# A change to a kernel

A Trainium2 kernel in raw Bass. Each change is traced through the code before it is run; then its result is given, and at the end why.

## The inputs

From the reference program:

~~~python
kernel_name = 'mk_metaformer_d1_conv_nhwc256_r4_6f48cd'
~~~

The reference program's inputs, by name, type and shape:

~~~text
x: float32 [2, 128, 16, 64]
L0_conv_t_norm: float32 [6, 64]
L0_conv_t_Win: float32 [6, 64, 296]
L0_conv_t_cw: float32 [6, 4, 160]
L0_conv_t_cb: float32 [6, 160]
L0_conv_t_dtb: float32 [6, 8]
L0_conv_t_Alog: float32 [6, 8]
L0_conv_t_D: float32 [6, 8]
L0_conv_t_gn: float32 [6, 128]
L0_conv_t_Wout: float32 [6, 128, 64]
L0_conv_b_norm: float32 [6, 64]
L0_conv_b_Win: float32 [6, 64, 296]
L0_conv_b_cw: float32 [6, 4, 160]
L0_conv_b_cb: float32 [6, 160]
L0_conv_b_dtb: float32 [6, 8]
L0_conv_b_Alog: float32 [6, 8]
L0_conv_b_D: float32 [6, 8]
L0_conv_b_gn: float32 [6, 128]
L0_conv_b_Wout: float32 [6, 128, 64]
L0_ffn_gate_w: float32 [64, 16]
L0_ffn_gate_b: float32 [16]
L0_ffn_w1: float32 [16, 64, 128]
L0_ffn_w2: float32 [16, 64, 128]
L0_ffn_w3: float32 [16, 128, 64]
~~~

## The kernel

This version passes the check below. Parts that the changes do not touch are left out, as marked.

~~~python
from contextlib import ExitStack
import concourse.bass as bass
from concourse import mybir
ALU = mybir.AluOpType
ACT = mybir.ActivationFunctionType
AX = mybir.AxisListType
F32 = mybir.dt.float32
BF16 = mybir.dt.bfloat16
P = 128
NBATCH = 2
C = 64
TOK = 2048
NPAIR = TOK // P
NL = 6
DIN = 128
NST = 16
HEADS = 8
HD = DIN // HEADS
DCONV = 4
CONVD = DIN + 2 * NST
PROJ = 2 * DIN + 2 * NST + HEADS
SEQ = (128, 16)
QS = (P // SEQ[0], P // SEQ[1])
BANDS = 16
E = 16
HID = 128
BH = NBATCH * HEADS
PART = 32
NPART = 3
FAR = -30000.0
CK = 512
# ... lines 32 to 38 stand in the diff
W_NA = W_DTB + HEADS
W_ALL = W_NA + HEADS
def build(nc, a, out, n_layers=NL):
    with ExitStack() as ctx:
        def sb(name, shape, dt=F32):
            return ctx.enter_context(nc.sbuf_tensor(name, shape, dt))
        def sem(name):
            return ctx.enter_context(nc.semaphore(name))
        bank = [ctx.enter_context(nc.psum_tensor(f"bank{i}", [P, CK], F32)) for i in range(8)]
        ident = sb("ident", [P, P])
        identb = sb("identb", [P, P], BF16)
        tri = [sb("tri_time", [P, P]), sb("tri_bands", [P, P])]
        mean64 = sb("mean64", [P, P])
        ones3 = sb("ones3", [P, P], BF16)
        head_row = sb("head_row", [P, BH, P], BF16)
# ... lines 54 to 61 stand in the diff
        bcur = [sb(f"bcur{s}", [P, CONVD], BF16) for s in range(2)]
        x_io = [sb("x_time_in", [P, TOK]), sb("x_bands_in", [P, TOK])]
        wide = [(SEQ[s] + DCONV - 1) * QS[s] for s in range(2)]
        h_pad = [sb(f"h_pad{s}", [P, NPAIR, wide[s]]) for s in range(2)]
        slot = [[[sb(f"slot{s}{u}{b}", [P, wide[s]]) for b in range(2)] for u in range(2)] for s in range(2)]
        sq = sb("sq", [P, TOK])
        rstd = sb("rstd", [P, TOK])
        dtv = sb("dtv", [P, NPAIR * BH])
        dta = sb("dta", [P, NPAIR * BH])
        dtl = sb("dtl", [P, NPAIR * BH])
        dt_half = sb("dt_half", [P, NPAIR * BH])
        dta_log = sb("dta_log", [P, NPAIR * BH])
# ... lines 74 to 95 stand in the diff
        s_ld = sem("x_loaded")
        s_wld = sem("weights_loaded")
        s_const = sem("constants_made")
        s_wd = sem("weights_made")
        s_bld = sem("bias_rows_placed")
        s_ln = sem("norm_step")
        s_tp = sem("norm_transposed")
        s_x0 = sem("x0_ready")
# ... lines 104 to 111 left out
        hd_raw = sb("hd_raw", [P, 2, NL, 2, HEADS])
        cb_raw = sb("cb_raw", [2 * NL * CONVD // 16, 16])
        cb_rest = sb("cb_rest", [2 * NL * CONVD // 16, 16])
        cb_part = sb("cb_part", [2 * NL * CONVD // 16, NPART, 16], BF16)
        CBROWS = NL * CONVD // 16
        names = ("t", "b")
# ... lines 118 to 124 stand in the diff
        s_sq, s_ms, s_lnv, s_rstd, s_h = (sem(n) for n in (
            "squares", "mean_squares", "log_var", "rstd_ready", "h_ready"))
        s_dtp, s_v, s_abs, s_e, s_l, s_dt, s_dta, s_cum = (sem(n) for n in (
            "dt_projected", "dt_biased", "dt_abs", "dt_exp", "dt_log1p", "dt_ready", "dta_ready", "cum_ready"))
        s_hi, s_rest, s_mid, s_lo, s_pt, s_ct = (sem(n) for n in (
# ... lines 130 to 141 stand in the diff
        xq = rstd[:, 0:CK]
        zflat = z_all[:].rearrange("p a b c -> p (a b c)")
        sil = [zflat[:, CK * i:CK * (i + 1)] for i in range(2)]
        hid = [zflat[:, CK * (2 + i):CK * (3 + i)] for i in range(3)]
        gate_w = sb("gate_w", [P, NBATCH, E])
# ... lines 147 to 154 left out
        s_out = sem("out_stored")
        s_ew = sem("expert_weights_loaded")
        s_bt2, s_x1, s_gate, s_mix, s_prob = (sem(n) for n in (
            "conv_transposed", "x1_ready", "gate_ready", "mix_step", "prob_exp"))
        s_xq, s_h12, s_sil, s_hid, s_eo, s_acc = (sem(n) for n in (
# ... lines 160 to 164 left out
        def lhs(s, ap, first):
            return ap[:, QS[s] * first:QS[s] * first + P]
        def x_tokens(s, j, n):
            if s == 0:
                return x_io[0][:].rearrange("p (t v) -> p t v", v=P)[:, bass.ds(j, n), :]
            v = x_io[1][:].rearrange("p (v t q) -> p t v q", v=BANDS, q=QS[1])
            return v[:, bass.ds(j, n), :, :]
        def in_tiles(s, ap):
            if s == 0:
                return ap.rearrange("p (t v) -> p t v", v=P)
            return ap.rearrange("p (t v q) -> p t v q", v=BANDS, q=QS[1])
        block = ctx.enter_context(nc.Block())
        @block.sync
        def _(sp):
# ... lines 179 to 181 left out
            for s, nm in enumerate(names):
                for d in range(2):
                    rows = slice(C * d, C * d + C)
                    sp.dma_start(win_raw[rows, s], a[f"{nm}_Win"].rearrange("l c n -> c l n")).then_inc(s_wld, 16)
                    sp.dma_start(small[rows, s, :, 0:1], a[f"{nm}_norm"].rearrange("l (c o) -> c l o", o=1),
                                 allow_slow_non_contiguous=True).then_inc(s_wld, 16)
                    sp.dma_start(cw_raw[rows, s], a[f"{nm}_cw"][:, d, :].partition_broadcast(C)).then_inc(s_wld, 16)
                    sp.dma_start(cw_raw2[rows, s], a[f"{nm}_cw"][:, 2 + d, :].partition_broadcast(C)).then_inc(s_wld, 16)
                sp.dma_start(small[:, s, :, 1:2], a[f"{nm}_gn"].rearrange("l (c o) -> c l o", o=1),
                                 allow_slow_non_contiguous=True).then_inc(s_wld, 16)
                sp.dma_start(wout_raw[:, s], a[f"{nm}_Wout"].rearrange("l c n -> c l n")).then_inc(s_wld, 16)
                sp.dma_start(hd_raw[:, s, :, 0, :], a[f"{nm}_D"].partition_broadcast(P)).then_inc(s_wld, 16)
                sp.dma_start(hd_raw[:, s, :, 1, :], a[f"{nm}_Alog"].partition_broadcast(P)).then_inc(s_wld, 16)
                sp.dma_start(wall[:, :, s, W_DTB:W_DTB + HEADS], a[f"{nm}_dtb"].partition_broadcast(P)).then_inc(s_wld, 16)
                sp.dma_start(cb_raw[CBROWS * s:CBROWS * (s + 1), :],
                             a[f"{nm}_cb"].rearrange("l n -> (l n)").rearrange("(p f) -> p f", f=16)).then_inc(s_wld, 16)
            sp.wait_ge(s_wd, WD_CB)
            sp.wait_ge(s_const, N_CONST)
            brow = ball[:].rearrange("p s l n -> p (s l n)")
            for r in range(NPART):
                sp.dma_start(brow[r:r + 1, :].rearrange("o (p f) -> o p f", f=16),
                             cb_part[:, r, :]).then_inc(s_bld, 16)
            with sp.Fori(0, n_layers) as layer:
                for s in range(2):
                    g = 2 * layer + s
                    def stage_in(m, u, first):
# ... lines 208 to 214 stand in the diff
                            sp.dma_start(slot[s][u][b][C:P, 0:wide[s] - QS[s]], src[:, QS[s]:wide[s]]).then_inc(s_st[u], 16)
                    sp.wait_ge(s_h, NCK * g + 1)
                    stage_in(0, 0, True)
                    stage_in(0, 1, True)
                    with sp.Fori(1, NPAIR // 2) as m:
                        stage_in(m, 0, False)
                        stage_in(m, 1, False)
            sp.wait_ge(s_x, NPAIR * 2 * n_layers)
            sp.wait_ge(s_y, NPAIR * 2 * n_layers)
            for b in range(2):
                rows = slice(C * b, C * b + C)
                sp.dma_start(w1s[rows], a["w1"].rearrange("e c h -> c e h")).then_inc(s_ew, 16)
                sp.dma_start(w2s[rows], a["w2"].rearrange("e c h -> c e h")).then_inc(s_ew, 16)
                sp.dma_start(gate_w[rows, b, :], a["gate_w"]).then_inc(s_ew, 16)
            sp.dma_start(w3s, a["w3"].rearrange("e h c -> h e c")).then_inc(s_ew, 16)
            sp.dma_start(gate_b[:], a["gate_b"].partition_broadcast(P)).then_inc(s_ew, 16)
            sp.wait_ge(s_acc, N_ACC)
# ... lines 232 to 234 left out
            sp.wait_ge(s_out, 16 * NBATCH)
        @block.gpsimd
        def _(pool):
            made = [0]
            def const(ins):
                made[0] += 1
                ins.then_inc(s_const, 1)
                pool.wait_ge(s_const, made[0])
# ... lines 243 to 268 left out
            const(pool.affine_select(out=v, in_=v, compare_op=ALU.is_ge, fill=FAR, base=0,
                                     pattern=[[0, BH], [1, PART], [0, P // PART]], channel_multiplier=-1))
            const(pool.memset(cum_t[:], 0.0))
            v = cum_t[blocks].rearrange("p h (k t) -> p h k t", k=PART)
            const(pool.affine_select(out=v, in_=v, compare_op=ALU.not_equal, fill=1.0, base=0,
                                     pattern=[[0, NPAIR], [-1, PART], [0, P // PART]], channel_multiplier=1))
# ... lines 275 to 281 stand in the diff
                const(pool.memset(h_pad[s][:], 0.0))
            const(pool.memset(gate_w[:], 0.0))
            const(pool.iota(rank[:], pattern=[[-1, E]], base=E, channel_multiplier=0,
                            allow_small_or_imprecise_dtypes=True))
            assert made[0] == N_CONST
            pool.wait_ge(s_wd, WD_ALL)
            pool.wait_ge(s_bld, 16 * NPART)
            with pool.Fori(0, n_layers) as layer:
                for s in range(2):
                    g = 2 * layer + s
                    pool.wait_ge(s_x, NPAIR * g)
                    pool.tensor_copy(wcur[s][:], wall[:, bass.ds(layer, 1), s, :].rearrange("p l n -> p (l n)")
                                     ).then_inc(s_wcur, 1)
                    pool.tensor_copy(bcur[s][:], ball[:, s, bass.ds(layer, 1), :].rearrange("p l n -> p (l n)")
                                     ).then_inc(s_wcur, 1)
                    pool.wait_ge(s_wcur, 2 * g + 2)
# ... lines 298 to 344 stand in the diff
            pe.wait_ge(s_const, N_CONST)
            def to_features(done, tiles, count):
                for j in range(NPAIR):
                    t = pe.transpose(bank[j // 4][:, P * (j % 4):P * (j % 4) + P], tiles(j), ident[:])
# ... lines 349 to 352 left out
            with pe.Fori(0, n_layers) as layer:
                for s in range(2):
# ... lines 355 to 361 left out
                    for j in range(NPAIR):
                        if j % 4 == 0:
                            pe.wait_ge(s_h, NCK * g + j // 4 + 1)
                        mm = pe.matmul(bank[4][:, BH * j:BH * (j + 1)], lhs(s, hcols(s, j), DCONV - 1),
                                       w[:, W_DT:W_DT + BH], start=True, stop=True)
                    mm.then_inc(s_dtp, 1)
# ... lines 368 to 371 left out
                    for i in range(2):
                        ptb = bank[6 + i][:].bitcast(BF16)
                        for k in range(NPAIR // 2):
                            t = pe.transpose(ptb[0:NPART * PART, P * k:P * (k + 1)],
                                             parts[:, NPAIR // 2 * i + k].rearrange("p r h -> p (r h)"), identb[:])
                        t.then_inc(s_pt, 1)
                    def project(m, u, first):
# ... lines 379 to 409 stand in the diff
                        n = NPAIR * g + 2 * m + u
                        b, hh = q // 2, q % 2
                        if not first:
                            pe.wait_ge(s_exp, 4 * n + q - 1)
                        o = bank[2 + hh]
                        tile = cum_t[:, bass.ds(2 * m + u, 1), :].rearrange("p o t -> p (o t)")
                        h0 = HEADS * b + 4 * hh
                        pe.matmul(o[:], tile, head_neg[:, h0:h0 + 4, :].rearrange("p h t -> p (h t)"),
                                  start=True, stop=False, skip_group_check=True)
                        for h in range(4):
                            mm = pe.matmul(o[:, P * h:P * (h + 1)], head_row[:, h0 + h, :], tile,
                                           start=False, stop=(h == 3), skip_group_check=True)
# ... lines 422 to 453 stand in the diff
                        pr2 = (m - 1, u)
                        has_next = j is None or j + 1 < NPAIR
                        here = j is None or 0 <= j < NPAIR
                        if has_next:
                            project(*nxt, j is not None and j + 1 < 1)
# ... lines 459 to 465 stand in the diff
                        if has_next:
                            turn_bc(*nxt, j is not None and j + 1 < 1)
                        if here:
                            decays(m, u, 2, False)
# ... lines 470 to 477 stand in the diff
                        step(j // 2, j % 2, j)
                    with pe.Fori(1, NPAIR // 2 - 1) as m:
                        step(m, 0)
                        step(m, 1)
                    for j in range(NPAIR - 2, NPAIR + 2):
                        step(j // 2, j % 2, j)
            pe.wait_ge(s_x, NPAIR * 2 * n_layers)
            to_features(s_bt2, lambda j: x_io[0][:, P * j:P * j + P], 0)
            pe.wait_ge(s_x1, NCK)
# ... lines 487 to 489 left out
            for j in range(NPAIR):
                if j % 4 == 0:
                    pe.wait_ge(s_x0, NCK + j // 4 + 1)
                mm = pe.matmul(bank[4][:, NBATCH * E * j:NBATCH * E * (j + 1)], x_io[1][:, P * j:P * j + P],
                               gate_w[:].rearrange("p b e -> p (b e)"), start=True, stop=True)
            mm.then_inc(s_gate, 1)
            pe.wait_ge(s_mix, MIX_STEPS)
            with pe.Fori(0, NCK) as q:
                base = NSTEP * q
                def expert_in(i):
# ... lines 500 to 504 left out
                    rows = slice(C * b, C * b + C)
# ... lines 506 to 508 left out
                def expert_out(i):
# ... lines 510 to 513 left out
                    for t in range(4):
                        mm = pe.matmul(bank[6 + i % 2][:, C * t:C * (t + 1)], hid[i % 3][:, P * t:P * (t + 1)],
                                       w3s[:, e, :], start=True, stop=True)
                    mm.then_inc(s_eo, 1)
# ... lines 518 to 524 left out
        def _(act):
            def norm_scalar(k, eps):
                act.wait_ge(s_ln, LN_STEPS * k + 3)
                act.activation(x_io[1][:], sq[:], ACT.Square).then_inc(s_ln, 1)
                act.wait_ge(s_ln, LN_STEPS * k + 5)
                act.activation(stat2[:], stat2[:], ACT.Ln, bias=eps[:], scale=1.0 / C).then_inc(s_ln, 1)
                act.wait_ge(s_ln, LN_STEPS * k + 6)
                act.activation(stat2[:], stat2[:], ACT.Exp, scale=-0.5).then_inc(s_ln, 1)
            act.wait_ge(s_const, N_CONST)
# ... lines 534 to 536 left out
            with act.Fori(0, n_layers) as layer:
                for s in range(2):
                    g = 2 * layer + s
                    act.wait_ge(s_x0, NCK)
                    act.wait_ge(s_x, NPAIR * g)
                    for c in range(NCK):
                        act.activation(in_tiles(s, sq[:, CK * c:CK * (c + 1)]), x_tokens(s, 4 * c, 4),
                                       ACT.Square).then_inc(s_sq, 1)
                    for c in range(NCK):
                        act.wait_ge(s_ms, NCK * g + c + 1)
                        act.activation(rstd[:, CK * c:CK * (c + 1)], bank[c][:], ACT.Ln,
                                       bias=eps6[:]).then_inc(s_lnv, 1)
                    for c in range(NCK):
                        act.wait_ge(s_lnv, NCK * g + c + 1)
                        r = rstd[:, CK * c:CK * (c + 1)]
                        act.activation(r, r, ACT.Exp, scale=-0.5).then_inc(s_rstd, 1)
# ... lines 553 to 555 left out
                    act.activation(dta[:], dta[:], ACT.Exp, scale=-1.0).then_inc(s_e, 1)
                    act.wait_ge(s_e, g + 1)
                    act.activation(dtl[:], dta[:], ACT.Ln, bias=1.0).then_inc(s_l, 1)
                    act.wait_ge(s_cum, g + 1)
                    act.activation(parts[:, :, 0, 0:BH],
                                   bank[5][:, 0:NPAIR * BH].rearrange("p (j k) -> p j k", k=BH),
                                   ACT.Copy).then_inc(s_hi, 1)
                    act.wait_ge(s_pt, 2 * g + 1)
                    act.activation(cum_t[0:NPART * PART, 0:NPAIR // 2, :].rearrange("p j t -> p (j t)"),
                                   bank[6][:].bitcast(BF16)[0:NPART * PART, :], ACT.Copy).then_inc(s_ct, 1)
                    def tanh(m, u, first):
# ... lines 567 to 580 stand in the diff
                        if not first:
# ... lines 582 to 601 stand in the diff
                        pr2 = (m - 1, u)
                        has_next = j is None or j + 1 < NPAIR
                        here = j is None or 0 <= j < NPAIR
# ... lines 605 to 611 stand in the diff
                        if has_next:
                            copy_bc(*nxt)
                        if here:
# ... lines 615 to 621 stand in the diff
                        step(m, 0)
                        step(m, 1)
                    for j in range(NPAIR - 2, NPAIR + 2):
                        step(j // 2, j % 2, j)
            norm_scalar(1, eps5)
            act.wait_ge(s_mix, 3)
            act.activation(prob, prob, ACT.Exp).then_inc(s_prob, 1)
            act.wait_ge(s_x0, 2 * NCK)
            act.wait_ge(s_mix, MIX_STEPS)
            with act.Fori(0, NCK) as q:
                base = NSTEP * q
                act.wait_ge(s_acc, base)
                act.activation(xq, x_io[1][:, bass.ds(CK * q, CK)], ACT.Copy).then_inc(s_xq, 1)
                for i in range(NSTEP):
# ... lines 636 to 638 left out
                    act.activation(sil[i % 2], bank[2 * (i % 3)][:], ACT.Silu).then_inc(s_sil, 1)
        @block.vector
        def _(dve):
# ... lines 642 to 646 left out
            def norm_vector(k):
                dve.tensor_reduce(stat[:], xi, AX.X, ALU.add).then_inc(s_ln, 1)
                dve.wait_ge(s_ln, LN_STEPS * k + 1)
                dve.tensor_scalar(stat[:], stat[:], 1.0 / C, None, ALU.mult).then_inc(s_ln, 1)
                dve.wait_ge(s_ln, LN_STEPS * k + 2)
                dve.tensor_tensor(tm, xi, spread(stat[:], C), ALU.subtract).then_inc(s_ln, 1)
                dve.wait_ge(s_ln, LN_STEPS * k + 4)
                dve.tensor_reduce(stat2[:], sq2, AX.X, ALU.add).then_inc(s_ln, 1)
                dve.wait_ge(s_ln, LN_STEPS * k + 7)
                dve.tensor_tensor(tm, tm, spread(stat2[:], C), ALU.mult).then_inc(s_ln, 1)
            def from_banks(k, dst):
                for c in range(NCK):
                    dve.wait_ge(s_tp, NCK * k + c + 1)
                    dve.tensor_copy(dst[:, CK * c:CK * (c + 1)], bank[c][:]).then_inc(s_x0, 1)
            dve.wait_ge(s_const, N_CONST)
            dve.wait_ge(s_wld, 16 * N_WDMA)
            made = [0]
            def link(ins):
                made[0] += 1
                ins.then_inc(s_wd, 1)
# ... lines 667 to 695 left out
            dve.wait_ge(s_ld, 16 * NBATCH)
            norm_vector(0)
            from_banks(0, x_io[0])
            with dve.Fori(0, n_layers) as layer:
                for s in range(2):
                    g = 2 * layer + s
                    w = wcur[s]
                    for c in range(NCK):
# ... lines 704 to 707 left out
                        dve.tensor_tensor(h, x_tokens(s, 4 * c, 4), in_tiles(s, rstd[:, CK * c:CK * (c + 1)]),
                                          ALU.mult).then_inc(s_h, 1)
# ... lines 710 to 716 left out
                    dve.tensor_tensor(heads(dtv), heads(bank[4]), per_head(W_DTB), ALU.add).then_inc(s_v, 1)
                    dve.wait_ge(s_l, g + 1)
                    dve.scalar_tensor_tensor(out=dtl[:], in0=dtv[:], scalar=0.0, in1=dtl[:], op0=ALU.max,
                                             op1=ALU.add).then_inc(s_dt, 1)
                    dve.wait_ge(s_dt, 2 * g + 1)
                    dve.tensor_tensor(heads(dta_log), heads(dtl), per_head(W_NA), ALU.mult).then_inc(s_dta, 1)
                    dve.tensor_scalar(dt_half[:], dtl[:], 0.5, None, ALU.mult).then_inc(s_dt, 1)
# ... lines 724 to 726 left out
                    dve.tensor_tensor(r3, cum, parts[:, :, 0, 0:BH], ALU.subtract).then_inc(s_rest, 1)
                    dve.wait_ge(s_rest, g + 1)
                    dve.tensor_copy(parts[:, :, 1, 0:BH], r3).then_inc(s_mid, 1)
                    dve.wait_ge(s_mid, g + 1)
                    dve.tensor_tensor(parts[:, :, 2, 0:BH], r3, parts[:, :, 1, 0:BH], ALU.subtract).then_inc(s_lo, 1)
                    dve.wait_ge(s_pt, 2 * g + 2)
                    dve.tensor_copy(cum_t[0:NPART * PART, NPAIR // 2:, :].rearrange("p j t -> p (j t)"),
                                    bank[7][:].bitcast(BF16)[0:NPART * PART, :]).then_inc(s_ct, 1)
                    def gates(m, u, first):
# ... lines 736 to 756 stand in the diff
                    def weigh(m, u, q):
                        n, b, hh = NPAIR * g + 2 * m + u, q // 2, q % 2
                        dve.wait_ge(s_exp, 4 * n + q + 1)
                        if q == 0:
                            dve.wait_ge(s_gm, n + 1)
                        e = em[u][:, b, 4 * hh:4 * hh + 4, :]
                        dve.scalar_tensor_tensor(out=e, in0=e, scalar=1.0,
                                                 in1=gm[u][:, b:b + 1, :].to_broadcast([P, 4, P]),
                                                 op0=ALU.min, op1=ALU.mult).then_inc(s_m, 1)
# ... lines 766 to 788 stand in the diff
                        has_next = j is None or j + 1 < NPAIR
                        here = j is None or 0 <= j < NPAIR
                        if has_next:
                            gates(*nxt, j is not None and j + 1 < 2)
                        if j is None or 1 <= j <= NPAIR:
                            gate_y(*prv, j is not None and j - 1 < 2)
                        if here:
                            for q in range(4):
                                weigh(m, u, q)
# ... lines 798 to 804 stand in the diff
                        step(m, 0)
                        step(m, 1)
                    for j in range(NPAIR - 2, NPAIR + 2):
                        step(j // 2, j % 2, j)
            for c in range(NCK):
                dve.wait_ge(s_bt2, c + 1)
                v = x_in[:].rearrange("p j b c -> p (j b c)")[:, CK * c:CK * (c + 1)]
                dve.tensor_tensor(v, bank[c][:], v, ALU.add).then_inc(s_x1, 1)
# ... lines 813 to 816 left out
            def mixed(ins):
                made2[0] += 1
                ins.then_inc(s_mix, 1)
# ... lines 820 to 848 left out
            with dve.Fori(0, NCK) as q:
                base = NSTEP * q
                def hidden(i):
# ... lines 852 to 854 left out
                    dve.tensor_tensor(hid[i % 3], sil[i % 2], bank[2 * (i % 3) + 1][:], ALU.mult).then_inc(s_hid, 1)
                def accumulate(i):
# ... lines 857 to 860 left out
                    for t in range(4):
                        v = x_in[:, bass.ds(4 * q + t, 1), b, :].rearrange("p o c -> p (o c)")
                        ins = dve.scalar_tensor_tensor(
# ... lines 864 to 866 left out
                    ins.then_inc(s_acc, 1)
# ... lines 868 to 891 left out
~~~

## The check

Each version is built for the chip and then run in the instruction-level simulator with its race detector on. The run must end, and the outputs must be finite and agree with the reference within bounds. A version can fail by a data race, a semaphore race, a deadlock, NaN or inf, wrong values, a read of memory that it has not written, or a refusal by the build. The simulator fills memory that was never written with NaN and refuses most reads of bytes that still belong to an earlier tile.

## Change 1, to the kernel above

~~~diff
--- before.py
+++ after.py
@@ -32,7 +32,8 @@
 NCK = TOK // CK
 W_C0 = 0
 W_C1 = W_C0 + CONVD
-W_DT = W_C1 + CONVD + DIN
+W_Z = W_C1 + CONVD
+W_DT = W_Z + DIN
 W_OUT = W_DT + BH
 W_D = W_OUT + C
 W_DTB = W_D + DIN
@@ -54,8 +55,8 @@
         head_neg = sb("head_neg", [P, BH, P], BF16)
         eps6 = sb("eps6", [P, 1])
         eps5 = sb("eps5", [P, 1])
-        eps2 = sb("eps2", [P, NBATCH])
-        mhalf = sb("mhalf", [P, NBATCH])
+        mhalf = sb("mhalf", [P, P])
+        ones64 = sb("ones64", [P, C])
         wall = sb("wall", [P, NL, 2, W_ALL])
         ball = sb("ball", [P, 2, NL, CONVD], BF16)
         wcur = [sb(f"wcur{s}", [P, W_ALL]) for s in range(2)]
@@ -74,22 +75,21 @@
         rest = sb("rest", [P, NPAIR * BH])
         parts = sb("parts", [P, NPAIR, NPART, PART], BF16)
         cum_t = sb("cum_t", [P, NPAIR, P], BF16)
-        th = sb("th", [P, NBATCH, CONVD + DIN])
+        th = sb("th", [P, NBATCH, CONVD])
+        thz = sb("thz", [P, NBATCH, P])
         xbc = [sb(f"xbc{u}", [P, NBATCH, CONVD]) for u in range(2)]
-        z_all = sb("z_all", [P, NPAIR, NBATCH, DIN])
-        bct = [sb(f"bct{u}", [NST, NBATCH, 2, P]) for u in range(2)]
+        z_all = sb("z_all", [P, NPAIR, NBATCH, P])
+        bt = [sb(f"bt{u}", [2 * PART, P]) for u in range(2)]
+        ct = [sb(f"ct{u}", [2 * PART, P]) for u in range(2)]
         gm = [sb(f"gm{u}", [P, NBATCH, P]) for u in range(2)]
         em = [sb(f"em{u}", [P, NBATCH, HEADS, P]) for u in range(2)]
-        xdt = [sb(f"xdt{u}", [P, NBATCH, DIN]) for u in range(2)]
+        xdt = [sb(f"xdt{u}", [P, NBATCH, HEADS // 2, 2, 2 * HD]) for u in range(2)]
         xd = [sb(f"xd{u}", [P, NBATCH, DIN]) for u in range(2)]
-        yd = sb("yd", [P, NBATCH, DIN])
-        yg = [sb(f"yg{u}", [P, NBATCH, DIN]) for u in range(2)]
-        ysq = sb("ysq", [P, DIN])
-        ss = [sb(f"ss{u}", [P, NBATCH]) for u in range(2)]
-        var = sb("var", [P, NBATCH])
-        rr = sb("rr", [P, NBATCH])
-        yr = [sb(f"yr{u}", [P, NBATCH, DIN]) for u in range(2)]
-        yt = sb("yt", [P, NBATCH, P])
+        yg = [sb(f"yg{u}", [P, NBATCH, P]) for u in range(2)]
+        ysq = [sb(f"ysq{u}", [P, NBATCH, P]) for u in range(2)]
+        var = [sb(f"var{u}", [P, P]) for u in range(2)]
+        rr = [sb(f"rr{u}", [P, P]) for u in range(2)]
+        on = [sb(f"on{u}", [P, P]) for u in range(2)]
         x_in = sb("x_in", [P, NPAIR, NBATCH, C])
         stat = sb("stat", [P, NPAIR * NBATCH])
         stat2 = sb("stat2", [P, NPAIR * NBATCH])
@@ -118,7 +118,7 @@
         N_WDMA = 28
         WD_CB = 4
         WD_ALL = 34
-        N_CONST = 49
+        N_CONST = 51
         LN_STEPS = 8
         MIX_STEPS = 24
         s_ea = sem("exp_a_log")
@@ -130,12 +130,13 @@
             "cum_hi", "cum_rest", "cum_mid", "cum_lo", "parts_transposed", "cum_t_ready"))
         s_wcur = sem("current_weights")
         s_st = [sem("slot0_staged"), sem("slot1_staged")]
-        s_proj, s_th, s_xbc, s_z, s_bt, s_btc, s_g, s_gm = (sem(n) for n in (
-            "projected", "tanh_done", "xbc_ready", "z_ready", "bc_transposed", "bc_copied", "g_ready", "gm_ready"))
-        s_seg, s_exp, s_m, s_xdt, s_xd, s_y, s_yd, s_yg = (sem(n) for n in (
-            "seg_ready", "exp_done", "m_ready", "xdt_ready", "xd_ready", "y_ready", "y_plus_d", "y_gated"))
-        s_ss, s_var, s_rr, s_yr, s_yt, s_ytc, s_o, s_x = (sem(n) for n in (
-            "ss_ready", "var_ready", "r_ready", "y_normed", "y_transposed", "yt_copied", "o_ready", "x_updated"))
+        s_proj, s_zp, s_th, s_thz, s_xbc, s_z, s_bt, s_btc, s_g, s_gm = (sem(n) for n in (
+            "projected", "z_projected", "tanh_done", "tanh_z_done", "xbc_ready", "z_ready", "bc_transposed",
+            "bc_copied", "g_ready", "gm_ready"))
+        s_seg, s_exp, s_m, s_xdt, s_xd, s_y, s_yg = (sem(n) for n in (
+            "seg_ready", "exp_done", "m_ready", "xdt_ready", "xd_ready", "y_ready", "y_gated"))
+        s_ysq, s_o, s_ss, s_var, s_rr, s_on, s_x = (sem(n) for n in (
+            "y_squared", "o_ready", "ss_ready", "var_ready", "r_ready", "o_normed", "x_updated"))
         w1s = em[0][:].rearrange("p a b c -> p (a b c)").rearrange("p (e h) -> p e h", e=E)
         w2s = em[1][:].rearrange("p a b c -> p (a b c)").rearrange("p (e h) -> p e h", e=E)
         w3s = h_pad[0][:].rearrange("p j v -> p (j v)")[:, 0:E * C].rearrange("p (e c) -> p e c", e=E)
@@ -208,7 +209,7 @@
                         j = 2 * m + u
                         if not first:
                             sp.wait_ge(s_h, NCK * (g + 1))
-                            sp.wait_ge(s_proj, NPAIR * g + j - 1)
+                            sp.wait_ge(s_zp, NPAIR * g + j - 1)
                         for b in range(2):
                             src = hcols(s, j)[C * b:C * b + C, :]
                             sp.dma_start(slot[s][u][b][0:C, :], src).then_inc(s_st[u], 16)
@@ -275,7 +276,9 @@
             const(pool.memset(eps6[:], 1e-6))
             const(pool.memset(eps5[:], 1e-5))
             const(pool.memset(mhalf[:], -0.5))
-            const(pool.memset(eps2[:], 1e-6))
+            const(pool.memset(ones64[:], 1.0))
+            for u in range(2):
+                const(pool.memset(xdt[u][:], 0.0))
             const(pool.memset(ball[:], 0.0))
             const(pool.memset(parts[:], 0.0))
             for s in range(2):
@@ -298,47 +301,50 @@
                     pool.wait_ge(s_dt, 2 * g + 2)
                     def x_dt(m, u, first):
                         j, n = 2 * m + u, NPAIR * g + 2 * m + u
-                        pool.wait_ge(s_xbc, 2 * n + 2)
+                        pool.wait_ge(s_xbc, n + 1)
                         if not first:
                             pool.wait_ge(s_y, n - 1)
-                        xs = xbc[u][:, :, 0:DIN]
+                        for b in range(NBATCH):
+                            for r in range(2):
+                                ins = pool.tensor_tensor(
+                                    out=xdt[u][:, b, :, r, HD * r:HD * (r + 1)],
+                                    in0=xbc[u][:, b, 0:DIN].rearrange("p (k r d) -> p k r d", r=2, d=HD)[:, :, r, :],
+                                    in1=dt_half[:, bass.ds(BH * j, BH)].rearrange(
+                                        "p (b k r) -> p b k r", b=NBATCH, r=2)[:, b, :, r:r + 1]
+                                        .to_broadcast([P, HEADS // 2, HD]),
+                                    op=ALU.mult)
+                        ins.then_inc(s_xdt, 1)
                         pool.tensor_tensor(
-                            out=xdt[u][:].rearrange("p b (h d) -> p b h d", h=HEADS),
-                            in0=xs.rearrange("p b (h d) -> p b h d", h=HEADS),
-                            in1=dt_half[:, bass.ds(BH * j, BH)].rearrange("p (b h o) -> p b h o", b=NBATCH, o=1)
-                                .to_broadcast([P, NBATCH, HEADS, HD]),
-                            op=ALU.mult).then_inc(s_xdt, 1)
-                        if not first:
-                            pool.wait_ge(s_yd, n - 1)
-                        pool.tensor_tensor(
-                            out=xd[u][:], in0=xs,
+                            out=xd[u][:], in0=xbc[u][:, :, 0:DIN],
                             in1=wcur[s][:, W_D:W_D + DIN].rearrange("p (o d) -> p o d", o=1)
                                 .to_broadcast([P, NBATCH, DIN]),
                             op=ALU.mult).then_inc(s_xd, 1)
                     def norm(m, u, first):
-                        n = NPAIR * g + 2 * m + u
-                        pool.wait_ge(s_ss, 2 * n + 2)
-                        pool.tensor_tensor(out=var[:], in0=ss[u][:], in1=eps2[:], op=ALU.add).then_inc(s_var, 1)
+                        n, j = NPAIR * g + 2 * m + u, 2 * m + u
                         pool.wait_ge(s_var, n + 1)
-                        pool.tensor_tensor(out=rr[:], in0=var[:], in1=mhalf[:], op=ALU.pow).then_inc(s_rr, 1)
-                        pool.wait_ge(s_rr, n + 1)
-                        if not first:
-                            pool.wait_ge(s_yt, n - 1)
-                        pool.tensor_tensor(
-                            out=yr[u][:], in0=yg[u][:],
-                            in1=rr[:].rearrange("p (b o) -> p b o", o=1).to_broadcast([P, NBATCH, DIN]),
-                            op=ALU.mult).then_inc(s_yr, 1)
+                        if not first:
+                            pool.wait_ge(s_on, n - 1)
+                        pool.tensor_tensor(out=rr[u][:], in0=var[u][:], in1=mhalf[:], op=ALU.pow).then_inc(s_rr, 1)
+                    def add_x(m, u):
+                        n, j = NPAIR * g + 2 * m + u, 2 * m + u
+                        pool.wait_ge(s_on, n + 1)
+                        o = x_io[1 - s][:].rearrange("p (t v) -> p t v", v=P)[:, bass.ds(j, 1), :]
+                        if s == 1:
+                            o = o.rearrange("p t (q v) -> p t v q", v=SEQ[1])
+                        pool.tensor_tensor(out=o, in0=in_tiles(s, on[u][:]), in1=x_tokens(s, j, 1),
+                                           op=ALU.add).then_inc(s_x, 1)
                     def step(m, u, j=None):
                         if j is None or j + 1 < NPAIR:
                             x_dt(m + (u + 1) // 2, (u + 1) % 2, j is not None and j + 1 < 2)
-                        if j is None or j >= 1:
-                            norm(m + (u - 1) // 2, (u - 1) % 2, j is not None and j - 1 < 2)
+                        if j is None or j >= 2:
+                            norm(m - 1, u, j is not None and j - 2 < 2)
+                            add_x(m - 1, u)
                     for j in range(-1, 2):
                         step(j // 2, j % 2, j)
                     with pool.Fori(1, NPAIR // 2 - 1) as m:
                         step(m, 0)
                         step(m, 1)
-                    for j in range(NPAIR - 2, NPAIR + 1):
+                    for j in range(NPAIR - 2, NPAIR + 2):
                         step(j // 2, j % 2, j)
         @block.tensor
         def _(pe):
@@ -379,31 +385,39 @@
                         n = NPAIR * g + 2 * m + u
                         pe.wait_ge(s_st[u], 64 * ((NPAIR // 2) * g + m + 1))
                         if not first:
+                            pe.wait_ge(s_xbc, n)
+                        for b in range(2):
+                            src = slot[s][u][b][:]
+                            o = bank[0][:, CONVD * b:CONVD * (b + 1)]
+                            pe.matmul(o, ones3[:], bcur[s][:], start=True, stop=False, skip_group_check=True)
+                            pe.matmul(o, lhs(s, src, 0), w[:, W_C0:W_C0 + CONVD], start=False,
+                                      stop=False, skip_group_check=True)
+                            mm = pe.matmul(o, lhs(s, src, 2), w[:, W_C1:W_C1 + CONVD],
+                                           start=False, stop=True, skip_group_check=True)
+                        mm.then_inc(s_proj, 1)
+                        if not first:
                             pe.wait_ge(s_z, n)
                         for b in range(2):
-                            src = slot[s][u][b][:]
-                            o = bank[b]
-                            pe.matmul(o[:, 0:CONVD], ones3[:], bcur[s][:], start=True, stop=False,
-                                      skip_group_check=True)
-                            pe.matmul(o[:, 0:CONVD], lhs(s, src, 0), w[:, W_C0:W_C0 + CONVD], start=False,
-                                      stop=False, skip_group_check=True)
-                            mm = pe.matmul(o[:, 0:CONVD + DIN], lhs(s, src, 2), w[:, W_C1:W_C1 + CONVD + DIN],
-                                           start=False, stop=True, skip_group_check=True)
-                        mm.then_inc(s_proj, 1)
+                            mm = pe.matmul(bank[1][:, P * b:P * (b + 1)], w[C:P, W_Z:W_Z + DIN],
+                                           lhs(s, slot[s][u][b][C:P], 2), start=True, stop=True)
+                        mm.then_inc(s_zp, 1)
                     def turn_bc(m, u, first):
                         n = NPAIR * g + 2 * m + u
-                        pe.wait_ge(s_xbc, 2 * n + 2)
+                        pe.wait_ge(s_xbc, n + 1)
                         if not first:
                             pe.wait_ge(s_gm, n)
-                        for b in range(2):
-                            for k in range(2):
-                                t = pe.transpose(bank[4][0:NST, (2 * b + k) * P:(2 * b + k + 1) * P],
-                                                 xbc[u][:, b, DIN + NST * k:DIN + NST * (k + 1)], ident[:])
+                        for k in range(2):
+                            for b in range(2):
+                                row = PART * (2 * k + b)
+                                t = pe.matmul(bank[4][row:row + NST, 0:P],
+                                              xbc[u][:, b, DIN + NST * k:DIN + NST * (k + 1)], ident[:],
+                                              start=True, stop=True)
                         t.then_inc(s_bt, 1)
                     def b_dot_c(m, u):
-                        pe.wait_ge(s_btc, NPAIR * g + 2 * m + u + 1)
+                        pe.wait_ge(s_btc, 2 * (NPAIR * g + 2 * m + u) + 2)
                         for b in range(2):
-                            mm = pe.matmul(bank[4][:, P * b:P * (b + 1)], bct[u][:, b, 0, :], bct[u][:, b, 1, :],
+                            rows = slice(PART * b, PART * b + NST)
+                            mm = pe.matmul(bank[4][:, P * (1 + b):P * (2 + b)], bt[u][rows, :], ct[u][rows, :],
                                            start=True, stop=True)
                         mm.then_inc(s_g, 1)
                     def decays(m, u, q, first):
@@ -422,32 +436,35 @@
                         mm.then_inc(s_seg, 1)
                     def mix_states(m, u, first):
                         n = NPAIR * g + 2 * m + u
-                        pe.wait_ge(s_m, 4 * n + 4)
-                        pe.wait_ge(s_xdt, n + 1)
-                        if not first:
-                            pe.wait_ge(s_yd, n)
+                        pe.wait_ge(s_xd, n + 1)
+                        if not first:
+                            pe.wait_ge(s_yg, n)
                         for b in range(2):
-                            for h in range(HEADS):
-                                mm = pe.matmul(bank[5][:, DIN * b + HD * h:DIN * b + HD * (h + 1)], em[u][:, b, h, :],
-                                               xdt[u][:, b, HD * h:HD * (h + 1)], start=True, stop=True)
+                            pe.matmul(bank[5][:, P * b:P * (b + 1)], xd[u][:, b, :], ident[:], start=True,
+                                      stop=False, skip_group_check=True)
+                            pe.wait_ge(s_m, 4 * n + 2 * b + 2)
+                            for r in range(2):
+                                for k in range(HEADS // 2):
+                                    mm = pe.matmul(bank[5][PART * k:PART * (k + 1), P * b:P * (b + 1)],
+                                                   xdt[u][:, b, k, r, :], em[u][:, b, 2 * k + r, :],
+                                                   start=False, stop=(r == 1), skip_group_check=True)
                         mm.then_inc(s_y, 1)
-                    def turn_y(m, u, first):
-                        n = NPAIR * g + 2 * m + u
-                        pe.wait_ge(s_yr, n + 1)
-                        if not first:
-                            pe.wait_ge(s_ytc, n)
-                        for b in range(2):
-                            t = pe.transpose(bank[6][:, P * b:P * (b + 1)], yr[u][:, b, :], ident[:])
-                        t.then_inc(s_yt, 1)
                     def project_out(m, u, first):
                         n = NPAIR * g + 2 * m + u
-                        pe.wait_ge(s_ytc, n + 1)
-                        if not first:
-                            pe.wait_ge(s_x, n)
+                        pe.wait_ge(s_yg, n + 1)
+                        if not first:
+                            pe.wait_ge(s_on, n)
                         for b in range(2):
-                            mm = pe.matmul(bank[7][C * b:C * (b + 1), 0:P], w[:, W_OUT:W_OUT + C], yt[:, b, :],
+                            mm = pe.matmul(bank[6][C * b:C * (b + 1), 0:P], w[:, W_OUT:W_OUT + C], yg[u][:, b, :],
                                            start=True, stop=True)
                         mm.then_inc(s_o, 1)
+                        pe.wait_ge(s_ysq, n + 1)
+                        if not first:
+                            pe.wait_ge(s_var, n)
+                        for b in range(2):
+                            mm = pe.matmul(bank[7][C * b:C * (b + 1), 0:P], ones64[:], ysq[u][:, b, :],
+                                           start=True, stop=True)
+                        mm.then_inc(s_ss, 1)
                     def step(m, u, j=None):
                         nxt = (m + (u + 1) // 2, (u + 1) % 2)
                         prv = (m + (u - 1) // 2, (u - 1) % 2)
@@ -459,7 +476,7 @@
                         if j is None or 1 <= j <= NPAIR:
                             mix_states(*prv, j is not None and j - 1 < 1)
                         if j is None or j >= 2:
-                            turn_y(*pr2, j is not None and j - 2 < 1)
+                            project_out(*pr2, j is not None and j - 2 < 1)
                         if here:
                             decays(m, u, 0, j == 0)
                             decays(m, u, 1, j == 0)
@@ -470,8 +487,6 @@
                             decays(m, u, 3, False)
                         if has_next:
                             b_dot_c(*nxt)
-                        if j is None or j >= 2:
-                            project_out(*pr2, j is not None and j - 2 < 1)
                     step(-1, 1, -1)
                     pe.wait_ge(s_ct, 2 * (g + 1))
                     for j in range(2):
@@ -567,14 +582,18 @@
                         n = NPAIR * g + 2 * m + u
                         act.wait_ge(s_proj, n + 1)
                         if not first:
+                            act.wait_ge(s_xbc, n)
+                        act.activation(th[:].rearrange("p b c -> p (b c)"), bank[0][:, 0:NBATCH * CONVD], ACT.Tanh,
+                                       scale=0.5).then_inc(s_th, 1)
+                        act.wait_ge(s_zp, n + 1)
+                        if not first:
                             act.wait_ge(s_z, n)
-                        for b in range(2):
-                            act.activation(th[:, b, :], bank[b][:, 0:CONVD + DIN], ACT.Tanh,
-                                           scale=0.5).then_inc(s_th, 1)
+                        act.activation(thz[:].rearrange("p b c -> p (b c)"), bank[1][:, 0:NBATCH * P], ACT.Tanh,
+                                       scale=0.5).then_inc(s_thz, 1)
                     def copy_bc(m, u):
                         act.wait_ge(s_bt, NPAIR * g + 2 * m + u + 1)
-                        act.activation(bct[u][:].rearrange("p b k t -> p (b k t)"), bank[4][0:NST, :],
-                                       ACT.Copy).then_inc(s_btc, 1)
+                        act.activation(bt[u][:], bank[4][0:2 * PART, 0:P], ACT.Copy).then_inc(s_btc, 1)
+                        act.activation(ct[u][:], bank[4][2 * PART:P, 0:P], ACT.Copy).then_inc(s_btc, 1)
                     def exps(m, u, q, first):
                         n = NPAIR * g + 2 * m + u
                         act.wait_ge(s_seg, 4 * n + q + 1)
@@ -582,20 +601,18 @@
                             act.wait_ge(s_y, n - 1)
                         act.activation(em[u][:, q // 2, 4 * (q % 2):4 * (q % 2) + 4, :].rearrange("p h t -> p (h t)"),
                                        bank[2 + q % 2][:], ACT.Exp).then_inc(s_exp, 1)
-                    def squares(m, u):
+                    def squares(m, u, first):
                         n = NPAIR * g + 2 * m + u
                         act.wait_ge(s_yg, n + 1)
-                        for b in range(2):
-                            act.wait_ge(s_ss, 2 * n + b)
-                            act.activation(ysq[:], yg[u][:, b, :], ACT.Square, scale=0.5 * DIN ** -0.5,
-                                           accum_out=ss[u][:, b:b + 1]).then_inc(s_ss, 1)
-                    def copy_yt(m, u, first):
+                        if not first:
+                            act.wait_ge(s_ss, n - 1)
+                        act.activation(ysq[u][:], yg[u][:], ACT.Square, scale=0.5 * DIN ** -0.5).then_inc(s_ysq, 1)
+                    def add_eps(m, u, first):
                         n = NPAIR * g + 2 * m + u
-                        act.wait_ge(s_yt, n + 1)
-                        if not first:
-                            act.wait_ge(s_o, n)
-                        act.activation(yt[:].rearrange("p b t -> p (b t)"), bank[6][:, 0:2 * P],
-                                       ACT.Copy).then_inc(s_ytc, 1)
+                        act.wait_ge(s_ss, n + 1)
+                        if not first:
+                            act.wait_ge(s_rr, n - 1)
+                        act.activation(var[u][:], bank[7][:, 0:P], ACT.Identity, bias=eps6[:]).then_inc(s_var, 1)
                     def step(m, u, j=None):
                         nxt = (m + (u + 1) // 2, (u + 1) % 2)
                         prv = (m + (u - 1) // 2, (u - 1) % 2)
@@ -605,7 +622,7 @@
                         if has_next:
                             tanh(*nxt, j is not None and j + 1 < 1)
                         if j is None or j >= 2:
-                            copy_yt(*pr2, j is not None and j - 2 < 1)
+                            add_eps(*pr2, j is not None and j - 2 < 2)
                         if here:
                             exps(m, u, 0, j is not None and j < 2)
                             exps(m, u, 1, j is not None and j < 2)
@@ -615,7 +632,7 @@
                             exps(m, u, 2, j is not None and j < 2)
                             exps(m, u, 3, j is not None and j < 2)
                         if j is None or 1 <= j <= NPAIR:
-                            squares(*prv)
+                            squares(*prv, j is not None and j - 1 < 2)
                     for j in range(-1, 2):
                         step(j // 2, j % 2, j)
                     with act.Fori(1, NPAIR // 2 - 1) as m:
@@ -736,21 +753,19 @@
                         n, j = NPAIR * g + 2 * m + u, 2 * m + u
                         if not first:
                             dve.wait_ge(s_xd, n - 1)
-                        for b in range(2):
-                            dve.wait_ge(s_th, 2 * n + b + 1)
-                            dve.scalar_tensor_tensor(out=xbc[u][:, b, :], in0=th[:, b, 0:CONVD], scalar=1.0,
-                                                     in1=bank[b][:, 0:CONVD], op0=ALU.add, op1=ALU.mult
-                                                     ).then_inc(s_xbc, 1)
-                        for b in range(2):
-                            ins = dve.scalar_tensor_tensor(
-                                out=z_all[:, bass.ds(j, 1), b, :].rearrange("p o d -> p (o d)"),
-                                in0=th[:, b, CONVD:], scalar=1.0, in1=bank[b][:, CONVD:CONVD + DIN],
-                                op0=ALU.add, op1=ALU.mult)
-                            if b == 1:
-                                ins.then_inc(s_z, 1)
+                        dve.wait_ge(s_th, n + 1)
+                        dve.scalar_tensor_tensor(
+                            out=xbc[u][:].rearrange("p b c -> p (b c)"), in0=th[:].rearrange("p b c -> p (b c)"),
+                            scalar=1.0, in1=bank[0][:, 0:NBATCH * CONVD], op0=ALU.add, op1=ALU.mult
+                            ).then_inc(s_xbc, 1)
+                        dve.wait_ge(s_thz, n + 1)
+                        dve.scalar_tensor_tensor(
+                            out=z_all[:, bass.ds(j, 1), :, :].rearrange("p o b t -> p (o b t)"),
+                            in0=thz[:].rearrange("p b t -> p (b t)"), scalar=1.0, in1=bank[1][:, 0:NBATCH * P],
+                            op0=ALU.add, op1=ALU.mult).then_inc(s_z, 1)
                     def mask(m, u):
                         dve.wait_ge(s_g, NPAIR * g + 2 * m + u + 1)
-                        dve.scalar_tensor_tensor(out=gm[u][:], in0=bank[4][:, 0:2 * P].rearrange("p (b t) -> p b t", b=2),
+                        dve.scalar_tensor_tensor(out=gm[u][:], in0=bank[4][:, P:3 * P].rearrange("p (b t) -> p b t", b=2),
                                                  scalar=0.25,
                                                  in1=tri[s][:].rearrange("p (o t) -> p o t", o=1).to_broadcast([P, 2, P]),
                                                  op0=ALU.mult, op1=ALU.mult).then_inc(s_gm, 1)
@@ -766,23 +781,19 @@
                     def gate_y(m, u, first):
                         n, j = NPAIR * g + 2 * m + u, 2 * m + u
                         dve.wait_ge(s_y, n + 1)
-                        dve.wait_ge(s_xd, n + 1)
-                        dve.tensor_tensor(yd[:], bank[5][:, 0:2 * DIN].rearrange("p (b d) -> p b d", b=2), xd[u][:],
-                                          ALU.add).then_inc(s_yd, 1)
-                        dve.wait_ge(s_yd, n + 1)
                         dve.wait_ge(s_z, n + 1)
                         if not first:
-                            dve.wait_ge(s_yr, n - 1)
-                        dve.tensor_tensor(yg[u][:], yd[:], z_all[:, bass.ds(j, 1), :, :].rearrange("p o b d -> p (o b) d"),
+                            dve.wait_ge(s_ss, n - 1)
+                        dve.tensor_tensor(yg[u][:], bank[5][:, 0:2 * P].rearrange("p (b t) -> p b t", b=2),
+                                          z_all[:, bass.ds(j, 1), :, :].rearrange("p o b t -> p (o b) t"),
                                           ALU.mult).then_inc(s_yg, 1)
-                    def add_x(m, u):
-                        n, j = NPAIR * g + 2 * m + u, 2 * m + u
+                    def norm_out(m, u, first):
+                        n = NPAIR * g + 2 * m + u
                         dve.wait_ge(s_o, n + 1)
-                        o = x_io[1 - s][:].rearrange("p (t v) -> p t v", v=P)[:, bass.ds(j, 1), :]
-                        if s == 1:
-                            o = o.rearrange("p t (q v) -> p t v q", v=SEQ[1])
-                        d = in_tiles(s, bank[7][:, 0:P])
-                        dve.tensor_tensor(o, d, x_tokens(s, j, 1), ALU.add).then_inc(s_x, 1)
+                        dve.wait_ge(s_rr, n + 1)
+                        if not first:
+                            dve.wait_ge(s_x, n - 1)
+                        dve.tensor_tensor(on[u][:], bank[6][:, 0:P], rr[u][:], ALU.mult).then_inc(s_on, 1)
                     def step(m, u, j=None):
                         nxt = (m + (u + 1) // 2, (u + 1) % 2)
                         prv = (m + (u - 1) // 2, (u - 1) % 2)
@@ -798,7 +809,7 @@
                         if has_next:
                             mask(*nxt)
                         if j is None or j >= 2:
-                            add_x(m - 1, u)
+                            norm_out(m - 1, u, j is not None and j - 2 < 2)
                     for j in range(-1, 2):
                         step(j // 2, j % 2, j)
                     with dve.Fori(1, NPAIR // 2 - 1) as m:
~~~

### Trace

1. The diff in order.
   - Constants: `W_Z` is named. `W_DT` keeps its value.
   - Buffers: `mhalf` becomes [P,P], and `ones64`, `thz`, `bt`/`ct`, `on` are added. `xdt` becomes a padded [P,2,4,2,32]. `ysq`/`var`/`rr` are doubled. `yd`, `ss`, `yr`, `yt`, `eps2` go.
   - `N_CONST` goes from 49 to 51. Semaphores `s_zp`, `s_thz`, `s_ysq`, `s_on` arrive; `s_yd`, `s_yr`, `s_yt`, `s_ytc` leave.
   - SP: the slot guard is now `s_zp`.
   - Pool: four `xdt` writes, `xd`, `rr`, and `add_x`, which now increments `s_x`.
   - PE: z goes to bank 1 transposed, B/C to bank 4 rows 0/32/64/96, y transposed to bank 5, output to bank 6, sums of squares to bank 7.
   - ACT: one tanh per bank, two copies of bank 4, wide squares, `add_eps`.
   - DVE: wide gates, mask on columns P:3P, `gate_y`, `norm_out`.

2. Constants. `eps2` gives -1, `ones64` +1, the two `xdt` memsets +2: 49 + 2 = 51, matching `N_CONST`. Both halves of every 32-wide `xdt` block are zeroed before PE starts, since PE waits `s_const`. Only `HD*r:HD*(r+1)` is rewritten, so the other half stays zero.

3. Space. Per partition: `mhalf` +504, `ones64` +256, `th`+`thz` 0, `bt`/`ct` against `bct` -2048, `xdt` +2048, `ysq` +1536, `var`/`rr` about +2032, `on` +1024, `yd`/`yr`/`yt` -4096. Growth is near 1 KiB; the total cannot be formed.

4. z projection. `w[C:P, W_Z:W_Z + DIN]` with `lhs(s, slot[s][u][b][C:P], 2)` has K=64 at partition 64 on both operands. Slot rows C:P hold the source shifted by `QS[s]`, so offset 2 there is tap 3, the current token. Do the z weights sit only in rows C:P? The lines that fill `wall` are left out; an unconvolved z needs the current tap, which is that half. Output is [channel, token] in bank 1, 256 columns. Bank 0 holds 2×160 = 320 columns; b=1's start clears bits after b=0's group is finished.

5. Guards on banks 0 and 1. PE waits `s_xbc` n and `s_z` n before overwriting; DVE's `s_xbc` and `s_z` follow its reads, which follow ACT's `s_th` and `s_thz`. `th` and `thz` use the same counts. SP waits `s_zp` ≥ 16g+j-1, that is tile j-2 fully read, because `s_zp` follows both uses of the slot.

6. Bank 4. `turn_bc` writes 16 rows at 0, 32, 64, 96; `copy_bc` reads all 128 rows of columns 0:128. Are rows 16:32 unwritten? The dt projection `bank[4][:, BH * j:BH * (j + 1)]`, j to 15, wrote columns 0:256 on all 128 partitions earlier in the group. The bytes are finite leftovers, and `rows = slice(PART * b, PART * b + NST)` never consumes them. `b_dot_c` waits `2n+2`, both copies. `turn_bc` next waits `s_gm` n, after the mask read P:3P.

7. Row tiles in `b_dot_c`. b=0 contracts at partitions 0:16 and b=1 at 32:48, both into bank 4 with nothing between them. The Trainium skill says, on PSUM, that two matmuls from different row tiles into one bank and quadrant can collide on the chip. The columns are disjoint and one engine issues them in order; MATMULs complete in program order. No bytes overlap, so whether a check reports this depends on it modelling row-tile concurrency. It stays a moderate risk.

8. Bank 5. `xd.T @ ident` with start=True covers all four quadrants and sets their bits in 128 columns. The eight start=False matmuls per b then add at `PART*k`. Head 2k+r, channel d lands on 32k+16r+d, the original channel. b=1's start clears the bank's bits after b=0's sums are complete. `s_m` ≥ 4n+2 then 4n+4 matches weigh's q order. PE waits `s_xd`, which the pool posts after the four `xdt` writes; each Q7 core works in order, so they are covered. The removed `s_yd` guard on `xd` is replaced by `s_y` n-1, posted after PE's read.

9. Output path. `yg[u]` is rewritten after `s_ss` n-1, which follows both the `s_o` matmuls and the `ysq` read. `var` waits `s_rr`, `rr` waits `s_on`, `on` waits `s_x`, all n-1 for depth two. Bank 6 waits `s_on` n, bank 7 waits `s_var` n. The first uses in a group come after `s_ct` 2(g+1), which covers the parts copies from banks 6 and 7. The pool touches only SBUF here: `rr`, `var`, `mhalf`, `on`, `x_io`. Scaling after the output matmul is algebraically equal, since rr depends only on the token and b.

10. Deadlock over step j. PE: project j+1, mix j-1, project_out j-2 (needs `s_ysq` of j-2, made in ACT step j-1 from `gate_y` in DVE step j-1). ACT: tanh j+1, `add_eps` j-2 (needs PE's `s_ss` of step j), exps. Pool: x_dt j+1, norm j-2, add_x j-2, which waits for DVE's `norm_out` at the end of step j. `norm_out` needs `s_rr` only, posted before that wait. No cycle. The last step, j = 17, serves tile 15 on all four engines.

11. First loop trip. Steps -1..1 are peeled, so j=2 runs inside `Fori` with first=False. In layer 0, s=0, `add_eps`, the pool's `norm` and `norm_out` have n=0 and wait for `n - 1` = -1. Is that ever met? A signed comparison passes at once; an unsigned one would never pass. The Trainium skill does not say how a negative target is treated. The old code's waits bottomed out at 0, so this is new. With the plain reading of "greater or equal", 0 ≥ -1 holds.

12. Group change. ACT and the pool wait `s_x` 16g; `s_x` now comes from the pool after `s_on`, hence after PE's and DVE's work on that tile. DVE gets there through rstd. The final `s_x` of 192 still arrives, 16 per group over 12 groups.

13. Weighing. No certain fault was found. The riskiest new access is `copy_bc`'s full-height read of bank 4, closed by the dt projection's 256 columns. The residual risks are the -1 waits, which would hang, and the two row tiles in one bank. The forecast is a pass, with a hang as the runner-up.

Verdict before the run: it passes the check (chance of passing: 66 in 100).

### Result

The version failed with a data race.

~~~text
PsumBankConflict: PSUM bank conflict (core 0): PE WRITE(bank4) and the earlier PE WRITE(bank4) both use PSUM bank 4, partitions 0-31, and nothing orders them: the earlier instruction is PE instruction #66 and engine PE is only synchronized with PE instructions through #65. PSUM collision: two Tensor Engine matmuls from different row tiles (stationary operands at SBUF partitions 0 and 32, tiling mode 32x128) write the same PSUM bank quadrant (partitions 0-127 and 0-127) without ordering. The PE array runs different row tiles of one tiling mode concurrently; on trn2 this is NRT error 1004 (PSUM_COLLISION) at 4 or more fp32 columns per matmul and silently wrong sums at 1-2 columns.
Prior Instruction I-1031 :  PE Matmult wait:S[bc_copied]>=R[PE_tmp_1028] out=[dt.float32@bank4_set+128:[[512, 128], [1, 128]]] in=[dt.float32@ct0_set:[[128, 16], [1, 128]], dt.float32@bt0_set:[[128, 16], [1, 128]]] start_tensor_calc=True stop_tensor_calc=True tile_size=(32, 128) tile_position=(0, 0) 
Current Instruction I-1032 :  PE Matmult out=[dt.float32@bank4_set+256:[[512, 128], [1, 128]]] in=[dt.float32@ct0_set+4096:[[128, 16], [1, 128]], dt.float32@bt0_set+4096:[[128, 16], [1, 128]]] start_tensor_calc=True stop_tensor_calc=True tile_size=(32, 128) tile_position=(32, 0)  update:S[g_ready]++1
~~~

## Trying a fix

Step 7 found this fault: I-1031 and I-1032 are `b_dot_c`'s b=0 and b=1, at row tiles 0 and 32, both writing bank 4. Queue order leaves #66 unordered after its predecessor, so in this patch b=1 waits for b=0's own completion increment.

~~~diff
--- before.py
+++ after.py
@@ -415,10 +415,12 @@
                         t.then_inc(s_bt, 1)
                     def b_dot_c(m, u):
-                        pe.wait_ge(s_btc, 2 * (NPAIR * g + 2 * m + u) + 2)
+                        n = NPAIR * g + 2 * m + u
+                        pe.wait_ge(s_btc, 2 * n + 2)
                         for b in range(2):
                             rows = slice(PART * b, PART * b + NST)
-                            mm = pe.matmul(bank[4][:, P * (1 + b):P * (2 + b)], bt[u][rows, :], ct[u][rows, :],
-                                           start=True, stop=True)
-                        mm.then_inc(s_g, 1)
+                            if b == 1:
+                                pe.wait_ge(s_g, 2 * n + 1)
+                            pe.matmul(bank[4][:, P * (1 + b):P * (2 + b)], bt[u][rows, :], ct[u][rows, :],
+                                      start=True, stop=True).then_inc(s_g, 1)
                     def decays(m, u, q, first):
                         n = NPAIR * g + 2 * m + u
@@ -765,5 +767,5 @@
                             op0=ALU.add, op1=ALU.mult).then_inc(s_z, 1)
                     def mask(m, u):
-                        dve.wait_ge(s_g, NPAIR * g + 2 * m + u + 1)
+                        dve.wait_ge(s_g, 2 * (NPAIR * g + 2 * m + u) + 2)
                         dve.scalar_tensor_tensor(out=gm[u][:], in0=bank[4][:, P:3 * P].rearrange("p (b t) -> p b t", b=2),
                                                  scalar=0.25,
~~~

The wait at 2n+1 holds b=1 until b=0 has landed, and `mask` counts both products at 2n+2. The next tile's products follow `s_gm`, so consecutive tiles stay ordered. No other printed pair of one tiling mode shares a bank from two row tiles: the z products both start at partition 64. No space is added. The waits whose target is -1 in the first loop trip have not yet been reached and remain the main risk. Chance of passing: 77 in 100.

The patched version stopped with an error in the simulator.

~~~text
ValueError: sem-ge-reg wait on semaphore #152 (r_ready) compares with register Activation_tmp_2936 = -1, which the hardware reads as unsigned 4294967295. A wait value must be between 0 and 2147483647.
~~~

### A second try, on top of the first

The first fault is gone: the run now stops at a wait that the bank conflict hid. Semaphore #152, `r_ready`, is `s_rr`, and the -1 is ACT's `n - 1` in `add_eps`. Steps -1 to 1 are peeled, so j=2 is the first trip of `Fori(1, ...)`. There j is None, `first` is False, and m=1, u=0, g=0 give n=0. The flags `j - 2 < 2` exempt tiles 0 and 1, but no peeled step reaches j=2 or 3. The pool's `s_on` wait in `norm` and DVE's `s_x` wait in `norm_out` make the same slip. Peeling one more pair on these three engines lets the flags act and keeps the depth of two. Waiting for `n` instead would give that depth up.

~~~diff
--- before.py
+++ after.py
@@ -340,7 +340,7 @@
                             norm(m - 1, u, j is not None and j - 2 < 2)
                             add_x(m - 1, u)
-                    for j in range(-1, 2):
+                    for j in range(-1, 4):
                         step(j // 2, j % 2, j)
-                    with pool.Fori(1, NPAIR // 2 - 1) as m:
+                    with pool.Fori(2, NPAIR // 2 - 1) as m:
                         step(m, 0)
                         step(m, 1)
@@ -636,7 +636,7 @@
                         if j is None or 1 <= j <= NPAIR:
                             squares(*prv, j is not None and j - 1 < 2)
-                    for j in range(-1, 2):
+                    for j in range(-1, 4):
                         step(j // 2, j % 2, j)
-                    with act.Fori(1, NPAIR // 2 - 1) as m:
+                    with act.Fori(2, NPAIR // 2 - 1) as m:
                         step(m, 0)
                         step(m, 1)
@@ -813,7 +813,7 @@
                         if j is None or j >= 2:
                             norm_out(m - 1, u, j is not None and j - 2 < 2)
-                    for j in range(-1, 2):
+                    for j in range(-1, 4):
                         step(j // 2, j % 2, j)
-                    with dve.Fori(1, NPAIR // 2 - 1) as m:
+                    with dve.Fori(2, NPAIR // 2 - 1) as m:
                         step(m, 0)
                         step(m, 1)
~~~

The loops now start at m=2, where the smallest n in the three waits is 2, so no target is below 0. Every tile is still served once and no increment changes. In later groups the skipped waits are covered: ACT waits for `s_x` at 16g, DVE follows through `rstd`, and the pool's earlier `s_on` waits cover `rr`. The patch adds code but no SBUF. A fault further into the loop may remain hidden. Chance of passing: 81 in 100.

The patched version passed the check.

The passing run bears out both causes; the patched version was not run on a chip. The patch cures both faults and gives up only the overlap of the two `b_dot_c` products. The three peels were tested together, so the pool's and DVE's are not proven singly. The first try's cause says "leaves #66 unordered after its predecessor", but #66 is the earlier write, the b=0 product; the b=1 product was the unordered one.

## Why change 1 failed

The rule is in the message and on the Trainium skill's PSUM page: matmuls from different row tiles of one mode must not write one bank and quadrant at the same time, and disjoint columns do not help. With 128 fp32 columns in each product, error 1004 is to be expected on a chip. Before the change both products read `bct[u][:, b, 0, :]`, partitions 0:16 for either b, so they shared one row tile.

The second fault has its own rule, given by the first try's message: a wait target held in a register is read as unsigned, so a negative one is not a wait that has already been met. A distance-two guard written `n - 1` therefore needs tile 0 exempted. Before the change such waits bottomed out at 0, because the stages that used them ran at most one step behind; the change moved `norm` to two steps behind and gave `add_eps` and `norm_out` guards of that form there.

The trace in hindsight. Step 7 found the place, quoted the rule, then set it aside: "The columns are disjoint and one engine issues them in order; MATMULs complete in program order." Completion order was taken to exclude overlap. The skill's TensorE page says that matmuls in different row groups run concurrently, starts about 4 ns apart. Start partitions 0 and 32, one bank and no wait between were all printed, so this was certain, not "a moderate risk". Step 13's "No certain fault was found" and its choice of `copy_bc`'s read as the riskiest access repeat that error.

Step 10's "`norm_out` needs `s_rr` only" is incomplete: the printed code also waits for `s_o` and, where `first` is false, for `s_x`. The same waits stand in the patched version, which passed, so its finding of no cycle is not affected.

Step 11's count is right: at j=2 in layer 0, s=0, `norm`, `add_eps` and `norm_out` have n=0 and wait for -1. It asked the right question, signed or unsigned, and step 13 kept these waits as a risk, but "With the plain reading of "greater or equal", 0 ≥ -1 holds" chose the wrong answer, as the first try's run shows. The simulator refused the value with an error instead of hanging.

To carry over. When a change moves matmul operands to different 32-partition starts, check that matmuls of different row tiles of one tiling mode with no wait or explicit drain between them do not write the same PSUM bank and quadrant; disjoint columns and issue order on PE do not protect them. When it moves a stage further behind, check that the first loop trip gives no wait a negative target.
